# A change to a kernel

A Trainium2 kernel in raw Bass. Each change is traced through the code before it is run; then its result is given, and at the end why.

## The inputs

From the reference program:

~~~python
kernel_name = 'mk_early_fusion_d1_tok_img512_r4_20bc75'
~~~

The reference program's inputs, by name, type and shape:

~~~text
x: float32 [128, 3, 224, 224]
txt: float32 [128, 77, 128]
L0_tok_W: float32 [128, 2352]
L0_tok_b: float32 [128]
L0_tok_class_token: float32 [1, 128]
L0_tok_pos_embed: float32 [65, 128]
L0_attn_Wq: float32 [128, 128]
L0_attn_Wk: float32 [128, 128]
L0_attn_Wv: float32 [128, 128]
L0_attn_Wr: float32 [128, 128]
L0_attn_alpha: float32 [128]
L0_attn_beta: float32 [128]
L0_ffn_Wq: float32 [1024, 128]
L0_ffn_bq: float32 [1024]
L0_ffn_keys: float32 [8, 2, 128, 64]
L0_ffn_w_down_embed: float32 [16384, 128]
L0_ffn_w_up_embed: float32 [16384, 128]
~~~

## The kernel

This version passes the check below. Parts that the changes do not touch are left out, as marked.

~~~python
from contextlib import ExitStack
import concourse.bass as bass
from concourse import mybir
F32 = mybir.dt.float32
U32 = mybir.dt.uint32
ALU = mybir.AluOpType
ACT = mybir.ActivationFunctionType
AX = mybir.AxisListType
P = 128
D = 128
GRID, PATCH, CH = 8, 28, 3
IMG = GRID * PATCH
# ... lines 13 to 15 left out
N_POS = N_IMG_TOK + N_TXT
# ... lines 17 to 28 left out
BANK = 512
HEADS, TOPK, EXP = 8, 8, 128
PAIRS = [(0, 1, 8), (1, 1, 4), (2, 2, 2), (4, 4, 1)]
N_CAND = sum(ni * nj for _, ni, nj in PAIRS)
ROW = 2 * D
GELU_C = 0.7978845608028654
GELU_K = 0.044715
def group_size(g):
    return N_POS - GRP * g if isinstance(g, int) and g == N_GRP - 1 else GRP
def run_skewed(eng, count, stages):
    deepest = max(lag for lag, _ in stages)
    def step(s, parity_of_step, pair):
        for lag, fn in stages:
            if isinstance(s, int):
                if 0 <= s - lag < count:
                    fn(s - lag, (s - lag) % BUFS, (s - lag) // BUFS)
            else:
                parity = (parity_of_step - lag) % BUFS
                fn(s - lag, parity, pair - (lag + parity - parity_of_step) // BUFS)
    first = -(-deepest // BUFS) * BUFS
    last = first + (count - 1 - first) // BUFS * BUFS
    for s in range(first):
        step(s, None, None)
    with eng.Fori(first // BUFS, last // BUFS) as pair:
# ... lines 53 to 58 left out
def wait_at_gate(eng, sem, value, gate):
    eng.wait_ge(sem, value)
    eng.sem_inc(gate, 1)
def new_semaphores(nc, ctx, prefix, names):
    return [ctx.enter_context(nc.semaphore(f"{prefix}_{n}")) for n in names.split()]
# ... lines 64 to 69 left out
def build_embed(nc, m, x, txt, tok_wT, tok_b, cls, pos, attn_w, alpha, beta, wqT, bq, keysT):
    with ExitStack() as ctx:
# ... lines 72 to 90 left out
        acc = m.ps[:, 0:2, :]
        tp = m.ps[0:KC, 2:2 + 2 * T_RING, :]
# ... lines 93 to 109 left out
        def _(act):
# ... lines 111 to 121 left out
            act.sem_inc(act_copied, T_RING)
# ... lines 123 to 141 left out
        def _(pe):
            pe.sem_inc(transposed, X_CREDIT)
            pe.sem_inc(chunk_done, T_RING)
# ... lines 145 to 175 left out
        def _(dve):
            dve.sem_inc(sorted_, X_RING)
            dve.sem_inc(dve_copied, T_RING)
            dve.sem_inc(acc_read, 1)
            dve.wait_ge(const_in, 16 * (N_CONST + 2))
            dve.tensor_tensor(m.h[:, 0, :], clsb, posb[:, 0, :], ALU.mult).then_inc(cls_made, 1)
            with dve.Fori(0, GRID) as gy:
# ... lines 183 to 193 left out
                for b in range(2):
                    at = gy * GRID + (1 + HALF * b)
                    last = dve.tensor_tensor(m.h[:, bass.ds(at, HALF), :], blocks_of(acc[:, b, :], HALF),
                                             posb[:, bass.ds(at, HALF), :], ALU.mult)
                last.then_inc(acc_read, 1)
def reciprocal_deviations(nc, dve, act, m, step, root_done, variances_ready):
# ... lines 200 to 205 left out
    dve.tensor_scalar(t[:, :], var, EPS, None, ALU.add).then_inc(step, 1)
# ... lines 207 to 209 left out
    dve.tensor_tensor(t[:, :], t[:, :], m.rstd[:, :], ALU.mult).then_inc(step, 1)
    dve.wait_ge(step, variances_ready + 3)
    dve.tensor_tensor(t[:, :], t[:, :], m.rstd[:, :], ALU.mult).then_inc(step, 1)
    dve.wait_ge(step, variances_ready + 4)
    dve.tensor_scalar(t[:, :], t[:, :], -0.5, 1.5, ALU.mult, ALU.add).then_inc(step, 1)
    dve.wait_ge(step, variances_ready + 5)
    dve.tensor_tensor(m.rstd[:, :], m.rstd[:, :], t[:, :], ALU.mult).then_inc(step, 1)
    dve.wait_ge(step, variances_ready + 6)
def group_statistics(dve, m, at, n, step, before, gate):
    dve.sem_inc(gate, 1)
    for j in range(n):
        last = dve.bn_stats(m.bn6[:, j, :], m.h[:, at + j, :])
# ... lines 222 to 224 left out
        last = dve.bn_aggr(m.bn2[:, j, :], m.bn6[:, j, :])
# ... lines 226 to 228 left out
def build_statistics(nc, m):
    with ExitStack() as ctx:
# ... lines 231 to 233 left out
        def _(dve):
            dve.tensor_scalar(m.alphab[:, :], m.alphab[:, :], SCALE, None, ALU.mult)
            dve.tensor_scalar(m.betab[:, :], m.betab[:, :], SCALE, None, ALU.mult)
# ... lines 237 to 260 left out
def softmax_stages(nc, m, b, sems, r_bank, total):
# ... lines 262 to 271 left out
    def divide(pool):
        def fn(g, p, pair):
# ... lines 274 to 276 left out
            pool.tensor_tensor(w, w, bcast_last(b.rec[p][:, 0:n], D), ALU.mult).then_inc(divided, 1)
        return fn
    def sum_up(pe):
        def fn(g, p, pair):
            n = group_size(g)
            pe.wait_ge(divided, g + 1)
            pe.matmul(total[:, 0:n * D], m.ident[:, :], b.w[p][:, 0:n * D], start=isinstance(g, int) and g == 0,
                      stop=isinstance(g, int) and g == N_GRP - 1, skip_group_check=True).then_inc(summed, 1)
        return fn
    return exps, divide, sum_up
def build_query(nc, m):
    b = Softmax(m)
    with ExitStack() as ctx:
# ... lines 290 to 293 left out
        turn = [m.ps[:, p, :] for p in range(BUFS)]
        q = [m.ps[:, 2 + p, :] for p in range(BUFS)]
        total = m.ps[:, 4, :]
# ... lines 297 to 299 left out
        def _(pool):
            def norm(g, p, pair):
# ... lines 302 to 307 left out
                pool.tensor_tensor(x, x, m.rstd[:, bass.ds(at, n)].unsqueeze(2).to_broadcast([P, n, D]),
                                   ALU.mult).then_inc(normed, 1)
            run_skewed(pool, N_GRP, [(0, norm), (2, divide(pool))])
        @block.sync
        def _(sp):
            for p in range(BUFS):
                sp.sem_inc(saved[p], 16)
# ... lines 315 to 322 left out
        def _(act):
            act.sem_inc(copied, BUFS)
            act.sem_inc(exped, BUFS)
# ... lines 326 to 333 left out
        def _(pe):
            pe.sem_inc(turned, BUFS)
            pe.sem_inc(projected, BUFS)
            pe.sem_inc(summed, BUFS)
# ... lines 338 to 352 left out
        def _(dve):
            dve.sem_inc(logits, BUFS)
            dve.sem_inc(weighed, BUFS)
            def logit(g, p, pair):
# ... lines 357 to 360 left out
                dve.tensor_tensor(s, blocks_of(q[p][:, 0:n * D], n), bcast_mid(m.alphab[:, :], n), ALU.mult).then_inc(step, 1)
                dve.wait_ge(step, g + 1)
                dve.tensor_reduce(b.neg_max[p][:, 0:n], s, AX.X, ALU.max, negate=True).then_inc(logits, 1)
            def weigh(g, p, pair):
# ... lines 365 to 370 left out
                dve.tensor_tensor(hg, hg, q_g, ALU.add)
                dve.tensor_tensor(b.w[p][:, 0:n * D], b.e[p][:, 0:n * D], q[p][:, 0:n * D], ALU.mult).then_inc(weighed, 1)
            run_skewed(dve, N_GRP, [(0, logit), (1, weigh)])
            dve.wait_ge(summed, N_GRP + BUFS)
            dve.tensor_reduce(m.gq[:, :], total.rearrange("p (n d) -> p d n", d=D), AX.X, ALU.add).then_inc(done, 1)
def build_key(nc, m):
    b = Softmax(m)
    with ExitStack() as ctx:
# ... lines 379 to 381 left out
        k = [m.ps[:, p, :] for p in range(BUFS)]
        total = m.ps[:, 2, :]
# ... lines 384 to 393 left out
        def _(pe):
            pe.sem_inc(k_ready, BUFS)
            pe.sem_inc(summed, BUFS)
# ... lines 397 to 405 left out
        def _(act):
            act.sem_inc(exped, BUFS)
# ... lines 408 to 412 left out
        def _(dve):
            dve.sem_inc(r_ready, BUFS)
            dve.sem_inc(logits, BUFS)
            dve.sem_inc(weighed, BUFS)
            def logit(g, p, pair):
# ... lines 418 to 422 left out
                dve.tensor_tensor(r, blocks_of(k[p][:, 0:n * D], n), bcast_mid(m.gq[:, :], n), ALU.mult).then_inc(r_ready, 1)
                dve.wait_ge(r_ready, g + 1 + BUFS)
                dve.tensor_tensor(s, r, bcast_mid(m.betab[:, :], n), ALU.mult).then_inc(step, 1)
                dve.wait_ge(step, g + 1)
                dve.tensor_reduce(b.neg_max[p][:, 0:n], s, AX.X, ALU.max, negate=True).then_inc(logits, 1)
            def weigh(g, p, pair):
# ... lines 429 to 432 left out
                dve.tensor_tensor(b.w[p][:, 0:n * D], b.e[p][:, 0:n * D], b.r[p][:, 0:n * D], ALU.mult).then_inc(weighed, 1)
            run_skewed(dve, N_GRP, [(0, logit), (1, weigh)])
            dve.wait_ge(summed, N_GRP + BUFS)
            dve.tensor_reduce(m.gk[:, :], total.rearrange("p (n d) -> p d n", d=D), AX.X, ALU.add).then_inc(done, 1)
def build_value(nc, m, hmid):
    with ExitStack() as ctx:
        (stored, gate, gk_turned, gk_copied, v_ready, kv_ready, o_ready, step, added, root_done) = new_semaphores(
            nc, ctx, "v", "stored gate gk_turned gk_copied v_ready kv_ready o_ready step added root_done")
        v = [m.ps[:, p, :] for p in range(BUFS)]
        out = [m.ps[:, 2 + p, :] for p in range(BUFS)]
        gk_ps = m.ps[:, 4, 0:P]
# ... lines 444 to 455 left out
        def _(pe):
            pe.sem_inc(v_ready, BUFS)
            pe.sem_inc(o_ready, BUFS)
# ... lines 459 to 473 left out
        def _(dve):
            dve.sem_inc(kv_ready, BUFS)
            dve.sem_inc(added, BUFS)
# ... lines 477 to 479 left out
            def times_key(g, p, pair):
# ... lines 481 to 483 left out
                dve.tensor_tensor(blocks_of(kv[p][:, 0:n * D], n), blocks_of(v[p][:, 0:n * D], n),
                                  bcast_mid(gkT, n), ALU.mult).then_inc(kv_ready, 1)
            def add(g, p, pair):
# ... lines 487 to 489 left out
                dve.tensor_tensor(hg, hg, blocks_of(out[p][:, 0:n * D], n), ALU.add).then_inc(added, 1)
                dve.wait_ge(added, g + 1 + BUFS)
                group_statistics(dve, m, g * GRP, n, step, g * 3, gate)
            run_skewed(dve, N_GRP, [(0, times_key), (2, add)])
            reciprocal_deviations(nc, dve, None, m, step, root_done, 3 * N_GRP)
        @block.scalar
        def _(act):
            reciprocal_deviations(nc, None, act, m, step, root_done, 3 * N_GRP)
GATHERED = 3
ROUND_POS = GATHERED + 1
ROUNDS = N_POS // ROUND_POS
TAIL_POS = N_POS - ROUNDS * ROUND_POS
STEPS = GATHERED * HEADS
PREP = dict(norm=0, top_a=2, top_b=3, pairs=4, index=5)
DENSE_PREP = dict(norm=3, top_a=5, top_b=6, pairs=7)
HALF_HEADS = HEADS // 2
CHUNK_BLOCKS = 8
BANK_BLOCKS = BANK // P
CHUNK_RING = 4
TABLE_CHUNKS = EXP // CHUNK_BLOCKS
ROUND_CHUNKS = 2 * TABLE_CHUNKS
S_BANKS = EXP // BANK_BLOCKS
HOT = 4
ITEMS = P // (2 * HOT)
DOWN_AT = {0: 3, 1: 3, 2: 3, 3: 3, 4: 2, 5: 2}
ITEMS_AT = {**dict.fromkeys(range(6, 12), 2), **dict.fromkeys(range(12, 16), 1)}
UP_AT = dict.fromkeys(range(16, 24), 2)
FIRST_ITEM_STEP = min(ITEMS_AT)
def share(table, at):
    before = sum(n for s, n in table.items() if s < at)
    return list(range(before, before + table.get(at, 0)))
assert sum(DOWN_AT.values()) == sum(UP_AT.values()) == TABLE_CHUNKS and sum(ITEMS_AT.values()) == ITEMS
class Window:
    def __init__(self, r, buf, dense=True, first=False, last=False):
        self.r, self.buf, self.dense, self.first = r, buf, dense, first
        self.tile = r * GATHERED + buf
        self.pos = r * ROUND_POS + buf
        self.next_buf = (buf + 1) % GATHERED
        self.next_round = r + 1 if buf == GATHERED - 1 else r
        self.next_pos = self.next_round * ROUND_POS + self.next_buf
        self.prep = r * ROUND_POS + (2 + buf)
# ... lines 531 to 536 stand in the diff
    with eng.Fori(1, ROUNDS - 1) as r:
        for buf in range(GATHERED):
            run(Window(r, buf))
    for buf in range(GATHERED):
        run(Window(ROUNDS - 1, buf, last=True))
    for buf in range(TAIL_POS):
        run(Window(ROUNDS, buf, dense=False))
def build_experts(nc, m, table, down_t, up_t, hmid, out):
    with ExitStack() as ctx:
        (xn_made, x_turned, x_copied, q_made, q_biased, scored, keys_step, picked, weight_in,
         weights_exped, found) = new_semaphores(
            nc, ctx, "p", "xn_made x_turned x_copied q_made q_biased scored keys_step picked weight_in "
            "weights_exped found")
        (dots, gelu_in, tanhed, valued, diag_made, rows_used, gathering, sum_read, dve_gate) = new_semaphores(
            nc, ctx, "g", "dots gelu_in tanhed valued diag_made rows_used gathering sum_read dve_gate")
        rows_in = [ctx.enter_context(nc.semaphore(f"g_rows_in{h}")) for h in range(HEADS)]
        (split_step, split_made, split_turned, coef_made, hot_made, hot_scaled, g_made, v_done, s_made,
         s_taken, up_used, dense_read) = new_semaphores(
            nc, ctx, "d", "split_step split_made split_turned coef_made hot_made hot_scaled g_made v_done s_made "
            "s_taken up_used dense_read")
        chunk_in = [ctx.enter_context(nc.semaphore(f"d_chunk_in{i}")) for i in range(CHUNK_RING)]
        h_in = [ctx.enter_context(nc.semaphore(f"h_in{b}")) for b in range(GATHERED)]
        h_stored = [ctx.enter_context(nc.semaphore(f"h_stored{b}")) for b in range(GATHERED)]
        dense_in, dense_res_in, dense_stored = new_semaphores(nc, ctx, "h", "dense_in dense_res_in dense_stored")
        n_rows, n_v, n_ring = HEADS * TOPK * ROW, EXP * P, CHUNK_RING * CHUNK_BLOCKS * P
        assert n_rows + n_v + n_ring <= BIG
        rows = m.big[:, 0:n_rows].rearrange("p (s r) -> p s r", r=ROW)
        v = m.big[:, n_rows:n_rows + n_v].rearrange("p (b t) -> p b t", t=P)
        ring = m.big[:, n_rows + n_v:n_rows + n_v + n_ring].rearrange(
            "p (c b k) -> p c b k", c=CHUNK_RING, b=CHUNK_BLOCKS)
        o = 0
        def take(n, dtype=F32):
            nonlocal o
            o += n
            assert o <= SCRATCH, o
            ap = m.scratch[:, o - n:o]
            return ap if dtype == F32 else ap.bitcast(dtype)
        xn = [take(D) for _ in range(GATHERED + 1)]
        xT = take(P)
        dense_xT = take(P)
        qT = take(HEADS * P)
        best = take(2 * HEADS * TOPK)
        best_no = take(2 * HEADS * TOPK, U32)
        cand = take(HEADS * N_CAND)
        cand_expert = take(HEADS * N_CAND)
        top = take(HEADS * TOPK)
        top_no = take(HEADS * TOPK, U32)
        hit = take(HEADS * TOPK * N_CAND)
        expert = take(HEADS * TOPK)
        experts = [take(HEADS * TOPK, U32) for _ in range(GATHERED + 1)]
        wexp = take(HEADS * TOPK)
        wsum = take(HEADS)
        weight = [take(HEADS * TOPK) for _ in range(GATHERED + 1)]
        h_buf = [take(D) for _ in range(GATHERED)]
        dot = take(HEADS * TOPK)
        square = take(TOPK)
        gin = take(2 * TOPK)
        th = take(2 * TOPK)
        half_xw = take(2 * TOPK)
        value = take(2 * TOPK)
        diag = take(2 * TOPK * P)
        dense_h = take(D)
        dense_res = take(D)
        e1_no = take(HEADS * TOPK, U32)
        e2_no = take(HEADS * TOPK, U32)
        split = take(3 * P).rearrange("p (c n k) -> p c n k", c=3, n=2)
        coef = take(3 * P // 2).rearrange("p (c t) -> p c t", c=3)
        hot1 = [take(HOT * EXP) for _ in range(2)]
        hot2 = [take(HOT * EXP) for _ in range(2)]
        hot2w = [take(HOT * EXP) for _ in range(2)]
        x_ps = m.ps[:, 0, 0:P]
# ... lines 608 to 617 stand in the diff
        def _(sp):
            def stream(r):
                for c in range(ROUND_CHUNKS):
                    src = down_t if c < TABLE_CHUNKS else up_t
                    at = c % TABLE_CHUNKS * CHUNK_BLOCKS * P
                    old = c - CHUNK_RING
                    if 0 <= old < TABLE_CHUNKS:
                        sp.wait_ge(s_made, r * S_BANKS + (old + 1) * (CHUNK_BLOCKS // BANK_BLOCKS))
                    else:
                        old = c if old < 0 else old - TABLE_CHUNKS + CHUNK_RING
                        sp.wait_ge(up_used, r * TABLE_CHUNKS + (old + 1))
                    sp.dma_start(ring[:, c % CHUNK_RING].rearrange("p b k -> p (b k)"),
                                 src[:, at:at + CHUNK_BLOCKS * P]).then_inc(chunk_in[c % CHUNK_RING], 16)
            with sp.Fori(0, ROUNDS) as r:
                stream(r)
        @block.gpsimd
        def _(pool):
            def gather(w):
                wait_at_gate(pool, found, w.tile + 1, gathering)
                for head in range(HEADS):
                    wait_at_gate(pool, rows_used, w.tile * HEADS + (head + 1), gathering)
                    for k in range(head * TOPK, (head + 1) * TOPK):
                        pool.indirect_dma_start(out=rows[:, k, :], out_offset=None, in_=table,
                                                in_offset=bass.IndirectOffsetOnAxis(
                                                    ap=experts[w.buf][:, k:k + 1], axis=0)).then_inc(rows_in[head], 16)
            windows(pool, gather)
        @block.scalar
        def _(act):
            def copy_turned(q, to):
                act.wait_ge(x_turned, q + 1)
                nc.scalar.activation(to, x_ps, ACT.Copy).then_inc(x_copied, 1)
            def bias_queries(q, half):
                act.wait_ge(q_made, q * 2 + (half + 1))
                act.wait_ge(scored, q * 2 + (half + 1))
                for i in range(HALF_HEADS):
                    head = half * HALF_HEADS + i
                    last = nc.scalar.activation(qT[:, head * P:(head + 1) * P], q_ps[:, i, :], ACT.Identity,
                                                bias=m.bq[:, head:head + 1])
                last.then_inc(q_biased, 1)
            def exp_weights(q):
                act.wait_ge(weight_in, q + 1)
                nc.scalar.activation(wexp, wexp, ACT.Exp).then_inc(weights_exped, 1)
            def load(b, pos):
                act.dma_start(h_buf[b], hmid[:, pos, :]).then_inc(h_in[b], 16)
            def store_and_load(w, head):
# ... lines 663 to 678 stand in the diff
                if w.buf == 1 and head == 4 and w.dense and not (isinstance(w.r, int) and w.r == ROUNDS - 1):
                    act.wait_ge(xn_made, w.prep)
                    act.dma_start(dense_h, hmid[:, w.pos + (ROUND_POS + GATHERED - 1), :]).then_inc(dense_in, 16)
            def take_scores(w, c):
                for b in range(c * CHUNK_BLOCKS // BANK_BLOCKS, (c + 1) * CHUNK_BLOCKS // BANK_BLOCKS):
                    act.wait_ge(s_made, w.r * S_BANKS + (b + 1))
                    nc.scalar.activation(v[:, b * BANK_BLOCKS:(b + 1) * BANK_BLOCKS, :], work_ps[b % 2][:, :, :],
                                         ACT.Gelu_apprx_tanh).then_inc(s_taken, 1)
            def scale_hot(w, c):
                act.wait_ge(hot_made, w.r * ITEMS + (c + 1))
                for i in range(HOT):
                    t = c * HOT + i
# ... lines 691 to 703 stand in the diff
                                                scale=value[:, i:i + 1])
                last.then_inc(diag_made, 1)
            def run(w):
                for head in range(HEADS):
                    at = w.buf * HEADS + head
                    if w.prep is not None and head == PREP["norm"]:
                        copy_turned(w.prep, xT)
                    if w.dense_prep is not None and head == DENSE_PREP["norm"]:
                        copy_turned(w.dense_prep, dense_xT)
                    down, items = (share(DOWN_AT, at), share(ITEMS_AT, at)) if w.dense else ([], [])
                    for c in down[:1]:
                        take_scores(w, c)
                    if items and items[0] == 0:
                        scale_hot(w, 0)
# ... lines 718 to 724 stand in the diff
                        if c + 1 < ITEMS:
                            scale_hot(w, c + 1)
                    for prep, when in ((w.prep, PREP), (w.dense_prep, DENSE_PREP)):
                        if prep is None:
                            continue
                        if head == when["norm"]:
                            bias_queries(prep, 0)
                        if head == when["norm"] + 1:
                            bias_queries(prep, 1)
                        if head == when["pairs"]:
                            exp_weights(prep)
                    store_and_load(w, head)
            act.sem_inc(diag_made, DIAG_CREDIT)
            act.sem_inc(s_taken, S_CREDIT)
            for b in range(GATHERED):
                load(b, b)
            act.dma_start(dense_h, hmid[:, GATHERED, :]).then_inc(dense_in, 16)
            for q, to in enumerate((xT, dense_xT)):
                copy_turned(q, to)
                bias_queries(q, 0)
# ... lines 745 to 751 stand in the diff
            act.wait_ge(dense_stored, 16 * ROUNDS)
        @block.tensor
        def _(pe):
            pe.sem_inc(scored, 2)
            pe.sem_inc(rows_used, ROWS_CREDIT)
            pe.sem_inc(up_used, CHUNK_RING)
            def turn(q, b):
                pe.wait_ge(xn_made, q + 1)
                pe.transpose(x_ps, xn[b], m.ident[:, :]).then_inc(x_turned, 1)
            def query(q, half, xT_of):
                pe.wait_ge(x_copied, q + 1)
                pe.wait_ge(q_biased, q * 2 + half) if not (isinstance(q, int) and q * 2 + half == 0) else None
                for i in range(HALF_HEADS):
                    head = half * HALF_HEADS + i
                    last = pe.matmul(q_ps[:, i, :], m.wqT[:, head * P:(head + 1) * P], xT_of, start=True, stop=True)
                last.then_inc(q_made, 1)
            def score(q, half):
                pe.wait_ge(q_biased, q * 2 + (half + 1))
                pe.wait_ge(picked, q * 2 + (half + 1))
                for i in range(HALF_HEADS):
                    head = half * HALF_HEADS + i
                    last = pe.matmul(s_ps[:, 2 * i:2 * i + 2, :], qT[:, head * P:(head + 1) * P],
                                     m.keys[:, head, :], start=True, stop=True)
                last.then_inc(scored, 1)
            def dense_down(w, c):
                pe.wait_ge(chunk_in[c % CHUNK_RING], w.r * (16 * ROUND_CHUNKS // CHUNK_RING) + 16 * (c // CHUNK_RING + 1))
                for b in range(CHUNK_BLOCKS):
                    bank, col = divmod(c * CHUNK_BLOCKS + b, BANK_BLOCKS)
                    if col == 0:
                        pe.wait_ge(s_taken, w.r * S_BANKS + (bank + 1))
                    last = pe.matmul(work_ps[bank % 2][:, col, :], ring[:, c % CHUNK_RING, b, :], dense_xT, start=True, stop=True)
                    if col == BANK_BLOCKS - 1:
# ... lines 784 to 801 stand in the diff
                for b in range(CHUNK_BLOCKS):
                    block_no = c * CHUNK_BLOCKS + b
# ... lines 804 to 816 stand in the diff
            def run(w):
                for head in range(HEADS):
                    at = w.buf * HEADS + head
                    preps = [(q, when, b, xt) for q, when, b, xt in (
                        (w.prep, PREP, w.next_buf, xT), (w.dense_prep, DENSE_PREP, GATHERED, dense_xT)) if q is not None]
                    for q, when, b, xt in preps:
                        if head == when["norm"]:
                            turn(q, b)
                        if head == when["norm"] + 1:
                            score(q, 0)
                            query(q, 1, xt)
                    if w.dense:
                        if at == 1:
                            pe.wait_ge(split_made, w.r + 1)
                            for i in range(3):
                                last = pe.transpose(split_ps[:, i, :], split[:, i].rearrange("p n k -> p (n k)"), m.ident[:, :])
                            last.then_inc(split_turned, 1)
                        for c in share(DOWN_AT, at):
                            dense_down(w, c)
                        for c in share(ITEMS_AT, at)[:1]:
# ... lines 837 to 843 stand in the diff
                    for q, when, b, xt in preps:
                        if head == when["norm"]:
                            query(q, 0, xt)
                        if head == when["top_a"]:
                            score(q, 1)
            for q, b, xt in ((0, 0, xT), (1, GATHERED, dense_xT)):
                turn(q, b)
                query(q, 0, xt)
                score(q, 0)
# ... lines 853 to 864 stand in the diff
            def best_keys(q, half):
                wait_at_gate(dve, scored, q * 2 + (half + 3), dve_gate)
                at = half * HALF_HEADS * 2
                for i in range(2 * HALF_HEADS):
                    last = dve.max(best[:, (at + i) * TOPK:(at + i + 1) * TOPK], s_ps[:, i, :])
                last.then_inc(keys_step, 1)
                wait_at_gate(dve, keys_step, q * KEYS_STEPS + (half + 1), dve_gate)
                for i in range(2 * HALF_HEADS):
                    j = slice((at + i) * TOPK, (at + i + 1) * TOPK)
                    last = dve.max_index(best_no[:, j], best[:, j], s_ps[:, i, :])
                last.then_inc(picked, 1)
            def best_pairs(q):
                dve.wait_ge(picked, q * 2 + 3)
                sc = best.rearrange("p (h c r) -> p h c r", c=2, r=TOPK)
                no = best_no.rearrange("p (h c r) -> p h c r", c=2, r=TOPK)
                sums = cand.rearrange("p (h c) -> p h c", c=N_CAND)
                numbers = cand_expert.rearrange("p (h c) -> p h c", c=N_CAND)
                at = 0
                for i0, ni, nj in PAIRS:
                    for i in range(i0, i0 + ni) if nj > 1 else [i0]:
                        w = nj if nj > 1 else ni
                        shape = [P, HEADS, w]
                        rank = slice(i, i + 1) if nj > 1 else slice(i0, i0 + ni)
                        dve.tensor_tensor(sums[:, :, at:at + w], sc[:, :, 0, rank].to_broadcast(shape),
                                          sc[:, :, 1, 0:nj].to_broadcast(shape), ALU.add)
                        last = dve.scalar_tensor_tensor(
                            out=numbers[:, :, at:at + w], in0=no[:, :, 0, rank].to_broadcast(shape), scalar=float(EXP),
                            in1=no[:, :, 1, 0:nj].to_broadcast(shape), op0=ALU.mult, op1=ALU.add)
                        at += w
                last.then_inc(keys_step, 1)
                wait_at_gate(dve, keys_step, q * KEYS_STEPS + 3, dve_gate)
                for head in range(HEADS):
                    last = dve.max(top[:, head * TOPK:(head + 1) * TOPK], cand[:, head * N_CAND:(head + 1) * N_CAND])
                last.then_inc(keys_step, 1)
# ... lines 899 to 905 left out
            def expert_numbers(q, b, signal):
# ... lines 907 to 912 left out
                dve.tensor_tensor(by_head, by_head,
                                  cand_expert.rearrange("p (h c) -> p h c", c=N_CAND).unsqueeze(2)
                                  .to_broadcast([P, HEADS, TOPK, N_CAND]), ALU.mult).then_inc(keys_step, 1)
                dve.wait_ge(keys_step, q * KEYS_STEPS + 6)
                dve.tensor_reduce(expert, hits, AX.X, ALU.add).then_inc(keys_step, 1)
                dve.wait_ge(keys_step, q * KEYS_STEPS + 7)
                dve.tensor_copy(experts[b], expert).then_inc(signal, 1)
                dve.wait_ge(weights_exped, q + 1)
                w = wexp.rearrange("p (h r) -> p h r", r=TOPK)
                dve.tensor_reduce(wsum, w, AX.X, ALU.add).then_inc(keys_step, 1)
                dve.wait_ge(keys_step, q * KEYS_STEPS + 8)
                dve.reciprocal(wsum, wsum).then_inc(keys_step, 1)
                dve.wait_ge(keys_step, q * KEYS_STEPS + 9)
                return dve.tensor_tensor(weight[b].rearrange("p (h r) -> p h r", r=TOPK), w, bcast_last(wsum, TOPK), ALU.mult)
            def split_pairs(w):
                expert_numbers(w.dense_q, GATHERED, split_step).then_inc(split_step, 1)
                dve.wait_ge(split_step, w.r * 3 + 2)
                number = experts[GATHERED]
                dve.tensor_scalar(e1_no, number, EXP.bit_length() - 1, None, ALU.logical_shift_right)
                dve.tensor_scalar(e2_no, number, EXP - 1, None, ALU.bitwise_and).then_inc(split_step, 1)
                dve.wait_ge(split_step, w.r * 3 + 3)
                dve.tensor_copy(split[:, 0], bcast_mid(e1_no, 2))
                dve.tensor_copy(split[:, 1], bcast_mid(e2_no, 2))
                dve.tensor_copy(split[:, 2], bcast_mid(weight[GATHERED], 2)).then_inc(split_made, 1)
            def take_coef(w):
                dve.wait_ge(split_turned, w.r + 1)
                for side in range(2):
                    part = slice(P // 2 * side, P // 2 * (side + 1))
                    last = dve.tensor_copy(coef[part], split_ps[part, :, P // 2 * side:P // 2 * (side + 1)])
                last.then_inc(coef_made, 1)
            def make_hot(w, c):
                if c == 0:
                    dve.wait_ge(coef_made, w.r + 1)
                for hot, row in ((hot1, 0), (hot2, 1)):
                    last = dve.tensor_tensor(blocks_of(hot[c % 2], HOT), bcast_mid(m.count[:, :], HOT),
# ... lines 948 to 961 stand in the diff
                weigh_values(w, c)
            def down(w, head):
                x = dot[:, head * TOPK:(head + 1) * TOPK]
                pair = slice((head % 2) * TOPK, (head % 2 + 1) * TOPK)
                dve.wait_ge(rows_in[head], w.tile * (16 * TOPK) + 16 * TOPK)
                for k in range(TOPK):
                    row = rows[:, head * TOPK + k, 0:D]
                    last = dve.tensor_tensor_reduce(row, row, xn[w.buf], 1.0, 0.0, ALU.mult, ALU.add, x[:, k:k + 1])
                last.then_inc(dots, 1)
                dve.wait_ge(dots, w.tile * (2 * HEADS) + (2 * head + 1))
                dve.tensor_tensor(square, x, x, ALU.mult).then_inc(dots, 1)
                dve.scalar_tensor_tensor(out=half_xw[:, pair], in0=x, scalar=0.5,
                                         in1=weight[w.buf][:, head * TOPK:(head + 1) * TOPK], op0=ALU.mult, op1=ALU.mult)
# ... lines 975 to 986 stand in the diff
                    items = share(ITEMS_AT, at) if w.dense else []
                    if w.prep is not None and head == PREP["norm"]:
                        dve.wait_ge(h_in[w.next_buf], w.next_round * 16 + 16)
                        normalise(h_buf[w.next_buf], w.next_pos, w.next_buf)
                    if w.dense_prep is not None and head == DENSE_PREP["norm"]:
                        dve.wait_ge(dense_in, w.r * 16 + 32)
                        normalise(dense_h, w.r * ROUND_POS + (ROUND_POS + GATHERED), GATHERED)
# ... lines 994 to 999 stand in the diff
                    if w.dense and at == 2:
                        take_coef(w)
                    if w.prep is not None:
                        if head == PREP["top_a"]:
                            best_keys(w.prep, 0)
                        if head == PREP["top_b"]:
                            best_keys(w.prep, 1)
                        if head == PREP["pairs"]:
                            best_pairs(w.prep)
                        if head == PREP["index"]:
                            expert_numbers(w.prep, w.next_buf, found)
                    if w.dense_prep is not None:
                        if head == DENSE_PREP["top_a"]:
                            best_keys(w.dense_prep, 0)
                        if head == DENSE_PREP["top_b"]:
                            best_keys(w.dense_prep, 1)
                        if head == DENSE_PREP["pairs"]:
# ... lines 1017 to 1031 stand in the diff
            best_keys(0, 1)
            best_pairs(0)
            expert_numbers(0, 0, found)
            dve.wait_ge(dense_in, 16)
            normalise(dense_h, GATHERED, GATHERED)
            best_keys(1, 0)
# ... lines 1038 to 1043 stand in the diff
          down_t, up_t, out):
    hmid = nc.dram_tensor("hmid", (P, N_POS, D), F32, kind="Internal").ap()
    m = Core()
    with ExitStack() as ctx:
        def sb(name, shape):
            return ctx.enter_context(nc.sbuf_tensor(name, shape, F32))
        m.big = sb("big", [P, BIG])
        m.scratch = sb("scratch", [P, SCRATCH])
        m.h = m.big[:, 0:N_POS * D].rearrange("p (n d) -> p n d", d=D)
        m.work = m.big[:, N_POS * D:2 * N_POS * D]
        top = SCRATCH
        def keep(n):
            nonlocal top
            top -= n
            return m.scratch[:, top:top + n]
        m.attn_w = keep(4 * D).rearrange("p (n d) -> p n d", d=D)
        m.alphab, m.betab, m.gq, m.gk = (keep(D) for _ in range(4))
        m.newton = keep(N_POS)
        m.bn6 = keep(GRP * 6).rearrange("p (n k) -> p n k", k=6)
        m.bn2 = keep(GRP * 2).rearrange("p (n k) -> p n k", k=2)
        m.small = top
        m.ident = sb("ident", [P, P])
        m.wqT = sb("wqT", [P, HEADS * P])
        m.bq = sb("bq", [P, HEADS])
        m.keys = sb("keys", [P, HEADS, 2 * EXP])
        m.count = sb("count", [P, EXP])
        m.stat = sb("stat", [P, N_POS, 2])
        m.rstd = sb("rstd", [P, N_POS])
        m.ps = ctx.enter_context(nc.psum_tensor("ps", [P, 8, BANK], F32))
        build_embed(nc, m, x, txt, tok_wT, tok_b, cls, pos, [wq, wk, wv, wr], alpha, beta, ffn_wqT, ffn_bq, keysT)
        build_statistics(nc, m)
        build_query(nc, m)
        build_key(nc, m)
        build_value(nc, m, hmid)
        build_experts(nc, m, table, down_t, up_t, hmid, out)
def kernel(**inputs):
# ... lines 1080 to 1102 left out
    build(nc, *aps.values(), out)
    r = run_bass_kernel_spmd(nc, [{f"in_{k}": v for k, v in data.items()}], core_ids=[0])
    return r.results[0]["out_h"]
~~~

## The check

Each version is built for the chip and then run in the instruction-level simulator with its race detector on. The run must end, and the outputs must be finite and agree with the reference within bounds. A version can fail by a data race, a semaphore race, a deadlock, NaN or inf, wrong values, a read of memory that it has not written, or a refusal by the build. The simulator fills memory that was never written with NaN and refuses most reads of bytes that still belong to an earlier tile.

## Change 1, to the kernel above

~~~diff
--- before.py
+++ after.py
@@ -531,6 +531,13 @@
         self.dense_prep = None if last or not dense or buf < GATHERED - 1 else r * ROUND_POS + (ROUND_POS + 1)
         if not dense:
             self.prep = r * ROUND_POS + (1 + buf) if buf < TAIL_POS - 1 else None
+def earlier(w, head, lag):
+    if w.first and w.buf == 0 and head < lag:
+        return None
+    return w.tile - int(head < lag), (w.buf - int(head < lag)) % GATHERED, (head - lag) % HEADS, w.tile * HEADS + (head - lag)
+def last_step(lag):
+    tile = ROUNDS * GATHERED + TAIL_POS - 1
+    return tile, TAIL_POS - 1, HEADS - 1 - lag, tile * HEADS + HEADS - 1 - lag
 def windows(eng, run):
     for buf in range(GATHERED):
         run(Window(0, buf, first=True))
@@ -608,10 +615,10 @@
         split_ps = m.ps[:, 0, P:4 * P].rearrange("p (c t) -> p c t", c=3)
         q_ps = m.ps[:, 1, :].rearrange("p (h i) -> p h i", i=P)
         s_ps = m.ps[:, 2:4, :].rearrange("p b (h e) -> p (b h) e", e=EXP)
-        up_ps = m.ps[:, 4, 0:D]
+        up_ps = [m.ps[:, 4, b * D:(b + 1) * D] for b in range(GATHERED)]
         dense_ps = m.ps[:, 5, 0:D]
         work_ps = [m.ps[:, 6 + b, :].rearrange("p (n k) -> p n k", k=P) for b in range(2)]
-        S_CREDIT, ROWS_CREDIT, DIAG_CREDIT = 2, HEADS, 2
+        S_CREDIT, ROWS_CREDIT, DIAG_CREDIT, V_CREDIT, SUM_CREDIT = 2, HEADS, 2, 2, GATHERED
         KEYS_STEPS = 9
         block = ctx.enter_context(nc.Block())
         @block.sync
@@ -663,16 +670,16 @@
                 b = (w.buf - 1) % GATHERED
                 r = w.r if w.buf else w.r - 1
                 if not (w.first and w.buf == 0):
-                    if head == 1:
-                        act.wait_ge(sum_read, w.tile + 1)
+                    if head == 4:
+                        act.wait_ge(sum_read, w.tile + SUM_CREDIT)
                         act.dma_start(out[:, w.pos - 1 if w.buf else w.pos - 2, :], h_buf[b]).then_inc(h_stored[b], 16)
-                    if head == 3 and w.dense and not (isinstance(r, int) and r == ROUNDS - 1 and b >= TAIL_POS):
+                    if head == 6 and w.dense and not (isinstance(r, int) and r == ROUNDS - 1 and b >= TAIL_POS):
                         act.wait_ge(h_stored[b], r * 16 + 16)
                         load(b, (r + 1) * ROUND_POS + b)
-                if w.buf == 0 and head == 2 and not w.first:
+                if w.buf == 0 and head == 3 and not w.first:
                     act.wait_ge(dense_read, w.r + 1)
                     act.dma_start(out[:, w.pos - 1, :], dense_res).then_inc(dense_stored, 16)
-                if w.buf == 0 and head == 4 and w.dense:
+                if w.buf == 0 and head == 6 and w.dense:
                     if not w.first:
                         act.wait_ge(dense_stored, w.r * 16)
                     act.dma_start(dense_res, hmid[:, w.pos + GATHERED, :]).then_inc(dense_res_in, 16)
@@ -691,13 +698,15 @@
                     last = nc.scalar.activation(hot2w[c % 2][:, i * EXP:(i + 1) * EXP], hot2[c % 2][:, i * EXP:(i + 1) * EXP],
                                                 ACT.Copy, scale=coef[:, 2, t:t + 1])
                 last.then_inc(hot_scaled, 1)
-            def head_values(w, head):
+            def tanh(w, head):
                 k = head % 2
                 act.wait_ge(gelu_in, w.tile * HEADS + (head + 1))
                 nc.scalar.activation(th[:, k * TOPK:(k + 1) * TOPK], gin[:, k * TOPK:(k + 1) * TOPK], ACT.Tanh,
                                      scale=GELU_C * GELU_K).then_inc(tanhed, 1)
-                act.wait_ge(valued, w.tile * HEADS + (head + 1))
-                act.wait_ge(rows_used, w.tile * HEADS + (head - 1 + ROWS_CREDIT))
+            def diagonals(tile, b, head, s):
+                k = head % 2
+                act.wait_ge(valued, s + 1)
+                act.wait_ge(rows_used, s + (ROWS_CREDIT - 1))
                 for k8 in range(TOPK):
                     i = k * TOPK + k8
                     last = nc.scalar.activation(diag[:, i * P:(i + 1) * P], m.ident[:, :], ACT.Copy,
@@ -718,7 +727,9 @@
                     for c in items[:1]:
                         if c + 1 < ITEMS:
                             scale_hot(w, c + 1)
-                    head_values(w, head)
+                    tanh(w, head)
+                    if earlier(w, head, 1):
+                        diagonals(*earlier(w, head, 1))
                     for c in down[1:]:
                         take_scores(w, c)
                     for c in items[1:]:
@@ -745,7 +756,8 @@
                 bias_queries(q, 1)
                 exp_weights(q)
             windows(act, run)
-            act.wait_ge(sum_read, ROUNDS * GATHERED + TAIL_POS + 1)
+            diagonals(*last_step(0))
+            act.wait_ge(sum_read, ROUNDS * GATHERED + TAIL_POS + SUM_CREDIT)
             act.dma_start(out[:, N_POS - 1, :], h_buf[TAIL_POS - 1]).then_inc(h_stored[TAIL_POS - 1], 16)
             for b in range(GATHERED):
                 act.wait_ge(h_stored[b], 16 * (ROUNDS + (1 if b < TAIL_POS else 0)))
@@ -784,18 +796,18 @@
                         last.then_inc(s_made, 1)
             def lay_out(w, c):
                 pe.wait_ge(hot_scaled, w.r * ITEMS + (c + 1))
-                pe.wait_ge(v_done, w.r * ITEMS + (c + 1))
                 if c == 0:
                     pe.wait_ge(s_taken, w.r * S_BANKS + (S_BANKS + S_CREDIT))
-                for i in range(HOT):
-                    for side in range(2):
-                        part = slice(P // 2 * side, P // 2 * (side + 1))
+                for side in range(2):
+                    pe.wait_ge(v_done, w.r * (2 * ITEMS) + (2 * c + side + 1))
+                    part = slice(P // 2 * side, P // 2 * (side + 1))
+                    for i in range(HOT):
                         last = pe.matmul(work_ps[side][:, i, :], hot1[c % 2][part, i * EXP:(i + 1) * EXP],
                                          hot2w[c % 2][part, i * EXP:(i + 1) * EXP], start=True, stop=True)
-                last.then_inc(g_made, 1)
+                    last.then_inc(g_made, 1)
             def dense_up(w, c):
                 if c == 0:
-                    pe.wait_ge(v_done, w.r * ITEMS + (ITEMS + 1))
+                    pe.wait_ge(v_done, w.r * (2 * ITEMS) + (2 * ITEMS + V_CREDIT))
                     pe.wait_ge(dense_read, w.r + 1)
                 n = TABLE_CHUNKS + c
                 pe.wait_ge(chunk_in[n % CHUNK_RING], w.r * (16 * ROUND_CHUNKS // CHUNK_RING) + 16 * (n // CHUNK_RING + 1))
@@ -804,13 +816,13 @@
                     last = pe.matmul(dense_ps, v[:, block_no, :], ring[:, n % CHUNK_RING, b, :],
                                      start=(block_no == 0), stop=(block_no == EXP - 1), skip_group_check=True)
                 last.then_inc(up_used, 1)
-            def head_sum(w, head):
+            def head_sum(tile, b, head, s):
                 if head == 0:
-                    pe.wait_ge(sum_read, w.tile + 1)
-                pe.wait_ge(diag_made, w.tile * HEADS + (head + 1 + DIAG_CREDIT))
+                    pe.wait_ge(sum_read, tile + 1)
+                pe.wait_ge(diag_made, s + (1 + DIAG_CREDIT))
                 for k in range(TOPK):
                     i = (head % 2) * TOPK + k
-                    last = pe.matmul(up_ps, diag[:, i * P:(i + 1) * P], rows[:, head * TOPK + k, D:ROW],
+                    last = pe.matmul(up_ps[b], diag[:, i * P:(i + 1) * P], rows[:, head * TOPK + k, D:ROW],
                                      start=(head == 0 and k == 0), stop=(head == HEADS - 1 and k == TOPK - 1),
                                      skip_group_check=True)
                 last.then_inc(rows_used, 1)
@@ -837,7 +849,8 @@
                             lay_out(w, c)
                         for c in share(UP_AT, at):
                             dense_up(w, c)
-                    head_sum(w, head)
+                    if earlier(w, head, 2):
+                        head_sum(*earlier(w, head, 2))
                     if w.dense:
                         for c in share(ITEMS_AT, at)[1:]:
                             lay_out(w, c)
@@ -853,12 +866,14 @@
                 query(q, 1, xt)
                 score(q, 1)
             windows(pe, run)
+            head_sum(*last_step(1))
+            head_sum(*last_step(0))
         @block.vector
         def _(dve):
             dve.sem_inc(picked, 1)
-            dve.sem_inc(sum_read, 1)
+            dve.sem_inc(sum_read, SUM_CREDIT)
             dve.sem_inc(dense_read, 1)
-            dve.sem_inc(v_done, 1)
+            dve.sem_inc(v_done, V_CREDIT)
             def normalise(h, pos, b):
                 dve.tensor_scalar(xn[b], h, m.stat[:, pos, 0:1], m.rstd[:, bass.ds(pos, 1)],
                                   ALU.subtract, ALU.mult).then_inc(xn_made, 1)
@@ -948,14 +963,13 @@
                                              bcast_last(coef[:, row, c * HOT:(c + 1) * HOT], EXP), ALU.is_equal)
                 last.then_inc(hot_made, 1)
             def weigh_values(w, c):
-                dve.wait_ge(g_made, w.r * ITEMS + (c + 1))
                 if c == 0:
                     dve.wait_ge(s_taken, w.r * S_BANKS + (S_BANKS + S_CREDIT))
                 for side in range(2):
+                    dve.wait_ge(g_made, w.r * (2 * ITEMS) + (2 * c + side + 1))
                     t = P // 2 * side + c * HOT
                     values = v[:, :, t:t + HOT].rearrange("p b t -> p t b")
-                    last = dve.tensor_tensor(values, values, work_ps[side][:, 0:HOT, :], ALU.mult)
-                last.then_inc(v_done, 1)
+                    dve.tensor_tensor(values, values, work_ps[side][:, 0:HOT, :], ALU.mult).then_inc(v_done, 1)
             def item(w, c):
                 if c + 1 < ITEMS:
                     make_hot(w, c + 1)
@@ -975,12 +989,19 @@
                 dve.wait_ge(dots, w.tile * (2 * HEADS) + (2 * head + 2))
                 dve.scalar_tensor_tensor(out=gin[:, pair], in0=square, scalar=1.0 / GELU_K, in1=x,
                                          op0=ALU.add, op1=ALU.mult).then_inc(gelu_in, 1)
-            def gelu(w, head):
+            def gelu(tile, b, head, s):
                 pair = slice((head % 2) * TOPK, (head % 2 + 1) * TOPK)
-                dve.wait_ge(tanhed, w.tile * HEADS + (head + 1))
-                dve.wait_ge(diag_made, w.tile * HEADS + (head + 1))
+                dve.wait_ge(tanhed, s + 1)
+                dve.wait_ge(diag_made, s + 1)
                 dve.scalar_tensor_tensor(out=value[:, pair], in0=th[:, pair], scalar=1.0, in1=half_xw[:, pair],
                                          op0=ALU.add, op1=ALU.mult).then_inc(valued, 1)
+            def add_sum(tiles, b):
+                dve.wait_ge(rows_used, tiles * HEADS + ROWS_CREDIT)
+                dve.tensor_tensor(h_buf[b], h_buf[b], up_ps[b], ALU.add).then_inc(sum_read, 1)
+            def add_dense(rounds):
+                dve.wait_ge(dense_res_in, rounds * 16)
+                dve.wait_ge(up_used, rounds * TABLE_CHUNKS + CHUNK_RING)
+                dve.tensor_tensor(dense_res, dense_res, dense_ps, ALU.add).then_inc(dense_read, 1)
             def run(w):
                 for head in range(HEADS):
                     at = w.buf * HEADS + head
@@ -994,6 +1015,8 @@
                     for c in items[:1]:
                         item(w, c)
                     down(w, head)
+                    if earlier(w, head, 1):
+                        gelu(*earlier(w, head, 1))
                     if w.dense and at == 0:
                         w.dense_q = 1 if w.first else (w.r * ROUND_POS + 1)
                         split_pairs(w)
@@ -1017,15 +1040,13 @@
                             best_pairs(w.dense_prep)
                     if w.dense and at == FIRST_ITEM_STEP - 1:
                         make_hot(w, 0)
-                    gelu(w, head)
                     for c in items[1:]:
                         item(w, c)
-                dve.wait_ge(rows_used, w.tile * HEADS + (HEADS + ROWS_CREDIT))
-                dve.tensor_tensor(h_buf[w.buf], h_buf[w.buf], up_ps, ALU.add).then_inc(sum_read, 1)
-                if w.dense and w.buf == GATHERED - 1:
-                    dve.wait_ge(dense_res_in, w.r * 16 + 16)
-                    dve.wait_ge(up_used, w.r * TABLE_CHUNKS + (TABLE_CHUNKS + CHUNK_RING))
-                    dve.tensor_tensor(dense_res, dense_res, dense_ps, ALU.add).then_inc(dense_read, 1)
+                    if not (w.first and w.buf == 0):
+                        if head == 3:
+                            add_sum(w.tile, (w.buf - 1) % GATHERED)
+                        if head == 1 and w.buf == 0:
+                            add_dense(w.r)
             dve.wait_ge(h_in[0], 16)
             normalise(h_buf[0], 0, 0)
             best_keys(0, 0)
@@ -1038,6 +1059,8 @@
             best_keys(1, 1)
             best_pairs(1)
             windows(dve, run)
+            gelu(*last_step(0))
+            add_sum(ROUNDS * GATHERED + TAIL_POS, TAIL_POS - 1)
 BIG = 36864
 SCRATCH = 11600
 def build(nc, x, txt, tok_wT, tok_b, cls, pos, wq, wk, wv, wr, alpha, beta, ffn_wqT, ffn_bq, keysT, table,
~~~

### Trace

1. Hunks in order.
- New helpers `earlier` and `last_step` map a step to the tile, buffer, head and flat step `s` lying `lag` steps back.
- `up_ps` becomes three slices `m.ps[:, 4, b * D:(b + 1) * D]`, all in PSUM bank 4. New constants are `V_CREDIT` 2 and `SUM_CREDIT` 3.
- ACT stores and loads of `h_buf` and `dense_res` move to heads 3, 4 and 6.
- ACT `head_values` splits into `tanh` (lag 0) and `diagonals` (lag 1), with a closing `diagonals(*last_step(0))`.
- PE `lay_out` goes side by side, with `g_made` and `v_done` counted per side. `head_sum` runs at lag 2 and writes `up_ps[b]`.
- DVE `weigh_values` signals per side. `gelu` runs at lag 1. `add_sum` moves to head 3 of the next tile and `add_dense` to head 1 of buffer 0.

2. Does `earlier` give each step once? In the first tile, `if w.first and w.buf == 0 and head < lag` returns None, so DVE and ACT skip step 0 and PE skips steps 0 and 1. At tile 1, head 0, lag 2 the result is tile 0, buffer 0, head 6, s = 8 - 2 = 6. In a loop round, buffer 0, head 1, lag 2 gives tile 3r - 1, buffer 2, head 7, s = 24r - 1. After the windows PE runs `last_step(1)` then `last_step(0)`, and ACT and DVE run `last_step(0)`. Every step occurs exactly once, in order.

3. Do the lagged credits close? `diagonals` of s waits `rows_used, s + (ROWS_CREDIT - 1)` = s + 7. After head_sum(s-2), `rows_used` is 8 + s - 1 = s + 7, so the same half of `diag` is free. `head_sum` waits `diag_made` at s + 3, which diagonals(s) produces over a credit of 2. `gelu(s)` waits `diag_made` at s + 1, the state after diagonals(s-2), so `value[:, pair]` is free. These agree.

4. Are `gin`, `th` and `half_xw` overwritten too early? They have two halves. down(s) writes the half of s; its last reader was step s-2. gelu(s-2) was issued at DVE step s-1, before down(s), after waiting `tanhed` of s-2, so ACT has finished reading that half of `gin`. tanh(s) waits `gelu_in` of s, which follows gelu(s-2) in the DVE queue, so `th` is free. Two halves suffice for a lag of one.

5. Can the lags make a circle? At DVE step s, down(s) needs rows whose gather waits `rows_used` s + 1, met by head_sum(s-8), issued at PE step s-6. gelu(s-1) needs tanh(s-1) and diagonals(s-3), both from ACT steps before s. ACT step s needs down(s) for tanh, then gelu(s-1) for diagonals. PE step s needs diagonals(s-2), from ACT step s-1. No dependency points forward.

6. The dense side. After item c side 0 of round r, `v_done` is 2 + 16r + 2c + 1. `lay_out(c+1)` side 0 waits 16r + 2c + 3, the same number, so bank 6 has been read. Side 1 works the same way on bank 7. `dense_up` waits 16r + 18, all 16 products plus the credit. DVE waits `g_made` at 16r + 2c + 1 for side 0, then one more for side 1. PE writing bank 7 while DVE reads bank 6 uses separate banks. `make_hot(c+1)` overwrites the `hot1` half of c-1 after `weigh_values(c-1)` waited for both sides. This reordering holds.

7. The stores. ACT at head 4 waits `sum_read, w.tile + SUM_CREDIT`. With w.tile = 1 that is 4 = 3 + one sum, posted by DVE at head 3. The load at head 6 waits `h_stored` for that buffer, and the next `normalise` of it is one tile later at head 0. `add_dense(w.r)` at r = 1 waits 16 on `dense_res_in` and 16 + 4 on `up_used`. ACT's head 3 store waits `dense_read` r + 1, and the reload at head 6 waits `dense_stored` 16r. The final `sum_read` wait counts all tiles plus 3.

8. What do three slices in one bank do to accumulation? D = 128 gives columns 0-127, 128-255 and 256-383. The Trainium skill (PSUM page) says a starting matmul clears the written bits of the whole bank in the quadrants it covers, leaving data. PE runs tile t head 7 before tile t+1 head 0, so no open group loses its bits. The finished sum keeps its data. Values are safe from this.

9. Can PE write bank 4 while DVE reads it? Take tile 0 finishing and tile 1 starting. DVE runs `dve.tensor_tensor(h_buf[b], h_buf[b], up_ps[b], ALU.add)` with b = 0 at tile 1 head 3, after `rows_used` reaches 8 + 8 = 16. PE issues head_sum(0, 7) at tile 1 head 1, which raises it to 16. At tile 1 head 2 PE issues head_sum(1, 0) into `up_ps[1]`, also bank 4, all 128 partitions.

10. What holds that PE write back? `pe.wait_ge(sum_read, tile + 1)` with tile 1 waits for 2, and `SUM_CREDIT` already gave 3, so it passes with no `add_sum` done. In the old code the value was w.tile + 1 over a credit of 1, so it waited for the preceding sum. The other wait is `diag_made` 8 + 3 = 11, given by diagonals at s = 8. That needs `valued` 9 from gelu(8), which DVE issues at tile 1 head 1, two steps before `add_sum`. Nothing in this chain includes the `add_sum` at head 3.

11. Does another wait order them later? `rows_used` 16 orders the read after tile 0's matmuls only. The head_sum of (1, 1) at PE head 3 needs gelu(9), issued at DVE head 2, still before `add_sum`. So the eight matmuls of (1, 0), and those of (1, 1), are unordered against DVE's read. The first wait that includes tile 0's sum is for tile 3. The slices are disjoint in bytes but share bank 4 in every quadrant. The PSUM page states that a TensorE write and a VectorE read in one bank and quadrant collide even at disjoint columns. The pattern recurs at every tile boundary.

12. Do the other shared banks of the printed code have this opening? In bank 0, `take_coef` is followed on DVE by the `normalise` whose `xn_made` PE waits for before the next `turn`. In bank 5, `dense_up` waits `dense_read`. Bank 4 is the one left open.

13. Weighing. The lags, credits, stores and dense halves count out, and the arithmetic is right. The missing order is between `add_sum`'s read of one third of bank 4 and the next tile's `head_sum` into another third, opened by `SUM_CREDIT` of 3. It exists in the program's ordering on every run, though the actual overlap depends on timing. The forecast is a PSUM bank conflict; the remaining doubt is whether the detector judges by bank or only by bytes.

Verdict before the run: it fails with a data race (chance of passing: 30 in 100).

### Result

The version failed with a data race.

~~~text
PsumBankConflict: PSUM bank conflict (core 0): PE WRITE(ps) and the earlier DVE READ(ps) both use PSUM bank 4, partitions 0-31, and nothing orders them: the earlier instruction is DVE instruction #1973 and engine PE is only synchronized with DVE instructions through #1972.
Prior Instruction I-10734 : DVE TensorTensor wait:S[g_rows_used]>=16 out=[dt.float32@scratch_set+4424:[[11600, 128], [1, 128]]] in=[dt.float32@scratch_set+4424:[[11600, 128], [1, 128]], dt.float32@ps_set+2048:[[4096, 128], [1, 128]]] op=AluOpType.add  update:S[g_sum_read]++1
Current Instruction I-7752 :  PE Matmult wait:S[g_diag_made]>=13 out=[dt.float32@ps_set+2176:[[4096, 128], [1, 128]]] in=[dt.float32@big_set+4224:[[36864, 128], [1, 128]], dt.float32@scratch_set+4944:[[11600, 128], [1, 128]]] start_tensor_calc=False stop_tensor_calc=False tile_size=(128, 128) tile_position=(0, 0) 
~~~

## Trying a fix

Steps 9 to 11 found it. `g_rows_used` 16 marks `add_sum` of tile 0; `g_diag_made` 13 with output offset 2176 is `head_sum` (1, 2), one head beyond those named. `SUM_CREDIT` must be 1, and `add_sum` must precede that wait without a circle.

~~~diff
--- before.py
+++ after.py
@@ -619,5 +619,5 @@
         dense_ps = m.ps[:, 5, 0:D]
         work_ps = [m.ps[:, 6 + b, :].rearrange("p (n k) -> p n k", k=P) for b in range(2)]
-        S_CREDIT, ROWS_CREDIT, DIAG_CREDIT, V_CREDIT, SUM_CREDIT = 2, HEADS, 2, 2, GATHERED
+        S_CREDIT, ROWS_CREDIT, DIAG_CREDIT, V_CREDIT, SUM_CREDIT = 2, HEADS, 2, 2, 1
         KEYS_STEPS = 9
         block = ctx.enter_context(nc.Block())
@@ -1044,5 +1044,5 @@
                         item(w, c)
                     if not (w.first and w.buf == 0):
-                        if head == 3:
+                        if head == 1:
                             add_sum(w.tile, (w.buf - 1) % GATHERED)
                         if head == 1 and w.buf == 0:
~~~

With credit 1, head 0 of each tile waits for every earlier sum. Leaving `add_sum` at head 3 would deadlock: `best_keys(w.prep, 1)` before it needs `score(q, 1)`, which PE issues after that head 0. At head 1, DVE needs only the preceding tile's head 7, issued at PE head 1, and PE waits for the sum at head 2. Store waits follow `SUM_CREDIT`. A hidden second fault is the main doubt. Chance of passing: 86 in 100.

The patched version passed the check.

The run confirms that credit 1 with `add_sum` at head 1 removes the conflict without a deadlock; the patched version was not run on a chip. It cures the fault, keeping lags and slices but giving up overlap of the next tile's sums with `add_sum`. "`SUM_CREDIT` must be 1" is false: waiting for `tile + SUM_CREDIT` also orders them. "DVE needs only" omits `item(w, 7)`, awaiting `lay_out(7)` at buffer 1.

## Why change 1 failed

The rule is in the PSUM page of the Trainium skill: a TensorE write and a VectorE read in one bank and quadrant collide even at disjoint columns. Before the change, a credit of 1 made `pe.wait_ge(sum_read, w.tile + 1)` include the preceding tile's sum, issued at that tile's end.

On a chip. By that page an overlap raises `PSUM_COLLISION` and spoils reads; whether timing overlaps is not run.

The trace in hindsight. Step 10, with the bank rule in step 11, decided it.

Step 6 is false: every "16r" should be 32r, and "16r + 18, all 16 products" should be 32r + 34 and 32 products, since 2·`ITEMS` = 32.

Step 11 is false: matmuls "of (1, 0), and those of (1, 1), are unordered" is wrong. PE issues both before `lay_out(11)`, whose `g_made` DVE awaits in `weigh_values` before `add_sum`; the open pair is (1, 2). Before it, PE's `lay_out(12)` waits `v_done` 26, item 11 side 1, which stops just short of `add_sum`. "The first wait that includes tile 0's sum is for tile 3" is also wrong: `diag_made` 14 for (1, 3) needs `gelu` of step 11, issued after `add_sum`.

The failing run settles step 13's doubt: the detector judges by bank and partitions. Step 13's "one third of bank 4" is false: a slice of 128 of the bank's 512 columns is a quarter of it.

To carry over. When an accumulator is split into column slices of one PSUM bank and its credit raised, check that each TensorE write is still ordered against every other engine's access to the other slices in the same quadrant, following every wait between the engines to find the exact open pair.
